# A change to a kernel

A Trainium2 kernel in raw Bass. Each change is traced through the code before it is run; then its result is given, and at the end why.

## The kernel

This version passes the check below. Parts that the changes do not touch are left out, as marked.

~~~python
from contextlib import ExitStack
import numpy as np
import concourse.bass as bass
from concourse import mybir
ALU = mybir.AluOpType
ACT = mybir.ActivationFunctionType
AX = mybir.AxisListType
F32 = mybir.dt.float32
F32R = mybir.dt.float32r
BF16 = mybir.dt.bfloat16
F16 = mybir.dt.float16
I32 = mybir.dt.int32
U32 = mybir.dt.uint32
P = 128
N = 625
R = 125
T = N // R
D = 512
# ... lines 19 to 38 left out
BLOCKS = (2 * N - E) // P + E
# ... lines 40 to 62 left out
PARTS = {1: (("a", 0), ("a", 1), ("y", 0), ("y", 1)),
         3: (("a", 0), ("g", 0), ("a", 1), ("g", 1), ("y", 0), ("a", 2), ("g", 2), ("y", 1), ("y", 2))}
STREAMS = {1: {"a": (("a", 0), ("a", 1)), "y": (("y", 0),), "z": (("y", 1),)},
# ... lines 66 to 71 stand in the diff
        self.eng, self.sem, self.n = eng, sem, base
    def __call__(self, ins):
        ins.then_inc(self.sem, 1)
        self.n = self.n + 1
    def sync(self):
        self.eng.wait_ge(self.sem, self.n)
def graph_network(nc, A, out):
    ctx = ExitStack()
    with ctx:
        sems = {}
        def S(name):
            if name not in sems:
                sems[name] = ctx.enter_context(nc.semaphore(name))
            return sems[name]
        def sb(name, shape, dt=F32):
            t = ctx.enter_context(nc.sbuf_tensor("sb_" + name, shape, dt))
            start[name] = nc.sbuf_base - 4 * int(np.prod(shape[1:]))
            return t
        start = {}
        def rounded(name, at, n):
            return nc.alloc_sbuf_tensor_at(f"sb_{name}_r{at}_{n}", [P, n], F32R, offset=start[name] + 4 * at)[:]
        bank = ctx.enter_context(nc.psum_tensor("bank", [P, 8, 512], F32))
        X = sb("X", [R, T, D])
# ... lines 95 to 114 left out
        dinvb = sb("dinvb", [P, N])
# ... lines 116 to 118 left out
        st = sb("st", [P, 8, 6])
# ... lines 120 to 142 left out
        nblk = sb("nblk", [P, 3, E])
        slot = sb("slot", [R, T, E])
# ... lines 145 to 150 stand in the diff
        m8 = sb("m8", [R, T, 8])
        i8 = sb("i8", [R, T, 8], U32)
# ... lines 153 to 155 left out
        W = sb("W", [P, 17408])
        rA = sb("rA", [P, T * D])
        rB = sb("rB", [P, T * D])
        rC = sb("rC", [P, C * N])
# ... lines 160 to 162 left out
        def rows(r):
            return r[0:R, 0:T * D].rearrange("p (t d) -> p t d", t=T)
        def feats(r, at=0):
            return r[:, at:at + C * N].rearrange("p (c n) -> p c n", c=C)
        QR, KR = rows(rA), rows(rB)
        QT, KT = feats(rC), feats(rDE)
        V = rDE[0:R, C * N:C * N + T * D].rearrange("p (t h d) -> p t h d", t=T, h=H)
        OT = feats(rB)
        YT = feats(rC)
        MT, HB = feats(rA), feats(rB)
        HC, X1T = feats(rC), feats(rDE)
# ... lines 174 to 176 left out
        PT = rA[0:R, 0:4 * N].rearrange("p (b t n) -> p b t n", b=4, t=T)
        RT = rF[:, 0:N]
        hg = rF[:, 0:2 * 376].rearrange("p (b n) -> p b n", b=2)
        hsH, hsL = (rounded(name, at, 2 * 376).rearrange("p (b n) -> p b n", b=2) for name, at in (("rF", 752), ("rB", 1264)))
        xH = {r: rounded(name, 0, C * N).rearrange("p (c n) -> p c n", c=C) for r, name in ((0, "XT"), (2, "rC"))}
        gx = [rounded(name, 0, C * N).rearrange("p (c n) -> p c n", c=C) for name in ("XN", "rA")]
        xL = gx[0]
        gw_hi = [rounded(name, 0, C * D) for name in ("rF", "rB")]
# ... lines 185 to 194 left out
        combH, combL = (rounded("rB", at, N)[0:E] for at in (0, 632))
        CB = rDE[:, 0:E * N].rearrange("p (e n) -> p e n", e=E)
        MASK = rG[0:R, :].rearrange("p (t n) -> p t n", t=T)
        unlinked = dinvb[0:R, :]
        CM = rvec[0:R].rearrange("p k d -> p (k d)")[:, 0:N]
        OH = rA[0:R, 0:4 * 640].bitcast(BF16).rearrange("p (s k n) -> p s k n", s=4, k=2)
        iota16 = rB[0:R, 0:320].bitcast(F16)
        idxi = rB[0:R, 320:320 + 2 * ET].bitcast(I32)
        idxf = rB[0:R, 480:480 + 2 * ET]
        count = rB[0:R, 640:640 + ET]
        sums = [b[0:R, at:at + T * NH] for b, at in ((rG, 0), (rF, 0), (rB, 900))]
        quot = [b[0:R, at:at + T * NH] for b, at in ((rDE, E * P), (rDE, E * P + T * NH), (rC, D))]
        cmx = rB[:, 1280:1280 + N]
        rcntb = rG[:, 700:700 + N]
        SQ = rF[0:R, 0:2 * D].rearrange("p (b n) -> p b n", b=2)
        BS = rA[0:R, 0:T * BASES].rearrange("p (t n) -> p t n", t=T)
        XW = rows(rA)
        AG = rB[0:R, 0:T * BASES].rearrange("p (t n) -> p t n", t=T)
        CV = rC[0:R, 0:4 * D].rearrange("p (b n) -> p b n", b=4)
# ... lines 214 to 216 left out
        def basis(eng, dst, t, b):
            return eng.tensor_tensor(dst.rearrange("p (h f) -> p h f", h=H),
                                     AG[:, t, b * DH:(b + 1) * DH].unsqueeze(1).broadcast_to([R, H, DH]),
                                     WGT[:, t].rearrange("p (h b) -> p h b", h=H)[:, :, b:b + 1].broadcast_to([R, H, DH]), ALU.mult)
        def mat(at, k, n):
            return W[:, at:at + k * n].rearrange("p (c n) -> p c n", c=k)
        Wl, Wr = mat(0, C, D), mat(2048, C, D)
        Wq, Wk, Wv, Wo = (mat(4096 + 2048 * i, C, D) for i in range(4))
        Wf1, Wf2 = mat(16384, C, P), W[:, 16896:17408]
        Wb, Wres = mat(0, C, BASES), mat(1024, C, D)
        W3 = mat(3072, C, D)
        M0 = [12288 + 1024 * e if e < 4 else 1024 * (e - 4) for e in range(E)]
# ... lines 229 to 235 stand in the diff
        dinvd = rG[0:R, 0:N].rearrange("p (t n) -> p t n", t=T)
# ... lines 237 to 242 stand in the diff
        both = pieces("rA", 0, 2) + pieces("rB", 0, 2) + pieces("XT", 0, 2) + pieces("rG", 4 * D, 1)
        space = {1: both + pieces("rDE", 640, 4) + pieces("W", 5120, 3) + pieces("XN", 0, 2),
                 3: both + pieces("AT", 0, 3) + pieces("rvec", 0, 2) + pieces("XN", 0, 2)}
        ring = {}
        for r in STREAMS:
            at = 0
            for name, k in SLOTS[r].items():
                ring[r, name] = [(space[r][at + 2 * i], space[r][at + 2 * i + 1]) for i in range(k)]
                at += 2 * k
# ... lines 252 to 257 left out
        def before(r, name):
            return 0 if r == 1 else BLOCKS * 2 * len(STREAMS[1][name])
        def split(r, p, h, b, kind):
            name = WHERE[r][p][0]
            return S(f"w_{kind}_{name}"), nth(r, p, h, b) + before(r, name)
        def used(r, p, b):
            return split(r, p, 1, b, "used")
        def low(eng, r, p, b, src):
            for h in range(2):
                hi, lo = half(r, p, h)
# ... lines 268 to 274 stand in the diff
        M1 = F1 // P
        biases = rDE[:, 4736:4736 + BLOCKS * M1].rearrange("p (b m) -> p b m", b=BLOCKS)
        bprod = rG[:, 0:BLOCKS * M1 * E].rearrange("p (b m e) -> p b m e", b=BLOCKS, m=M1)
        def part(i):
            return W[:, 2048 * i:2048 * (i + 1)] if i < 8 else rDE[:, 2560:2560 + 2048]
# ... lines 280 to 284 left out
        NORM = 6
        def step(s, causal):
# ... lines 287 to 293 stand in the diff
        LN = [16 * k if k < 2 else 16 * (k - 1) + 4 for k in range(9)]
        RT_ACT = {0: 0, 1: 5, 2: 8, 3: 13}
# ... lines 296 to 303 left out
        def soft(r, q):
            at = (M2 if r == 2 else M0)[q // 2] + D * (q % 2)
            return W[:, at:at + D], wH[q % 4], rounded("W", at, D)
        WL = {(r, q): soft(r, q) for r in (0, 2) for q in range(2 * E)}
        PLACE = {r: {p: i + (4 if r == 1 else 0) for i, p in enumerate(PARTS[r])} for r in PARTS}
        block = ctx.enter_context(nc.Block())
        def with_layers(sp):
            names = ("g_q_full", "g_k_full", "g_v_full", "g_wo_full")
            counts = (8, 8, 5, 8)
            def load(layer, after_first):
                for i in range(4):
                    if after_first:
                        sp.wait_ge(S(names[i]), layer * counts[i])
                    sp.dma_start(W[:, 4096 + 2048 * i:6144 + 2048 * i],
                                 A["w_g"][bass.ds(layer, 1), :, i].rearrange("l p n -> (l p) n")).then_inc(S(f"ld_g{i}"), 16)
                if after_first:
                    sp.wait_ge(S("g_w2_full"), layer * 8)
                sp.dma_start(W[:, 16384:17408], A["w_gf"][bass.ds(layer, 1)].rearrange("l p n -> (l p) n")).then_inc(S("ld_gf"), 16)
# ... lines 322 to 324 left out
                sp.dma_start(lvec[:], A["lvec"][bass.ds(layer, 1)].rearrange("l p n -> (l p) n")).then_inc(S("ld_lvec"), 16)
# ... lines 326 to 328 left out
        def blocks(sp, r, src):
            def weights(p, b, e, new):
                if new is not None:
                    sp.wait_ge(*split(r, p, 1, b - 1, "lo"))
                sp.dma_start(part(PLACE[r][p]), src[e, PARTS[r].index(p)],
                             cond=None if new is None else new > 0).then_inc(S(f"ld{r}_{p[0]}{p[1]}"), 16)
            def nodes(b):
                if not (isinstance(b, int) and b == 0):
                    sp.wait_ge(S("b_xt"), b + X0[r])
                sp.dma_start(xblk, XS[b * P:(b + 1) * P] if isinstance(b, int) else XS[bass.ds(b * P, P)]).then_inc(S("ld_xb"), 16)
            def expert(b):
                at = slice(b, b + 1) if isinstance(b, int) else bass.ds(b, 1)
                return sp.value_load(ebi[0:1, 0, at], min_val=0, max_val=E - 1)
            def changed(b):
                if isinstance(b, int) and b == 0:
                    return None
                at = slice(b, b + 1) if isinstance(b, int) else bass.ds(b, 1)
                return sp.value_load(ebi[0:1, 1, at], min_val=0, max_val=1)
# ... lines 347 to 353 left out
                return e, new
            sp.wait_ge(S("sl_vec"), SLOT_OPS * (r // 2 + 1))
# ... lines 356 to 362 stand in the diff
                    weights(p, 0, e, None)
                nodes(1)
                body1(1, e, None)
                with sp.Fori(2, BLOCKS) as b:
                    body1(b, expert(b - 1), changed(b - 1))
                weights(("y", 1), BLOCKS - 1, expert(BLOCKS - 1), changed(BLOCKS - 1))
# ... lines 369 to 372 left out
            with sp.Fori(1, BLOCKS) as b:
# ... lines 374 to 376 left out
                        nodes(b + 1)
                    weights(p, b, e, new)
# ... lines 379 to 386 stand in the diff
            sp.dma_start(gw[:], A["gw"]).then_inc(S("ld_small"), 16)
            sp.dma_start(rbias[:], A["rbias"].to_broadcast([P, RBW])).then_inc(S("ld_small"), 16)
            sp.dma_start(b2[:], A["b2"][0]).then_inc(S("ld_b2"), 16)
            for i in range(4):
                sp.dma_start(W[:, 4096 + 2048 * i:6144 + 2048 * i], A["w_a0"][:, i]).then_inc(S(f"ld_a0_{i}"), 16)
            sp.dma_start(W[:, 12288:16384].rearrange("p (e n) -> p e n", e=4),
                         A["w_m0"][0:4].rearrange("e p n -> p e n")).then_inc(S("ld_m0a"), 16)
            sp.wait_ge(S("h_full"), 8)
            sp.dma_start(W[:, 0:4096].rearrange("p (e n) -> p e n", e=4),
# ... lines 396 to 403 left out
            sp.dma_start(W[:, 0:3072], A["w_l2"]).then_inc(S("ld_l23"), 16)
            sp.dma_start(W[:, 3072:5120], A["w_l3"]).then_inc(S("ld_l23"), 16)
# ... lines 406 to 422 stand in the diff
            c(pool.memset(ident[:], 0.0))
            c(pool.memset(ones[:], 1.0))
            c(pool.memset(TRI[:], 1.0))
            c(pool.memset(LT[:], 1.0))
            c(pool.iota(THR[:], [[0, E], [P, PER]], base=0, channel_multiplier=0, allow_small_or_imprecise_dtypes=True))
            c(pool.iota(iota_b[:], [[1, BLOCKS]], base=0, channel_multiplier=0, allow_small_or_imprecise_dtypes=True))
            c(pool.memset(half8[:], -0.5))
# ... lines 430 to 435 stand in the diff
            c.sync()
            c(pool.affine_select(out=ident[:], in_=ident[:], compare_op=ALU.not_equal, fill=1.0,
                                 base=0, pattern=[[-1, P]], channel_multiplier=1))
            c(pool.affine_select(out=SELf, in_=SELf, compare_op=ALU.not_equal, fill=1.0,
                                 base=0, pattern=[[-1, E], [0, P]], channel_multiplier=1))
            c(pool.affine_select(out=CM[:, N - R:N], in_=CM[:, N - R:N], compare_op=ALU.is_ge, fill=NEG,
                                 base=0, pattern=[[-1, R]], channel_multiplier=1))
            c(pool.affine_select(out=TRI[:], in_=TRI[:], compare_op=ALU.is_gt, fill=0.0,
                                 base=0, pattern=[[1, R]], channel_multiplier=-1))
            c(pool.affine_select(out=LT[:], in_=LT[:], compare_op=ALU.is_gt, fill=0.0,
                                 base=0, pattern=[[1, E], [-1, E]], channel_multiplier=0))
            c.sync()
            c(pool.tensor_copy(SEL[:], SELf))
            assert c.n == CONSTS
# ... lines 450 to 454 left out
            def row_gains(before, k):
                for t in range(T):
                    pool.wait_ge(S("normed"), before + t + 1)
                    pool.tensor_tensor(XN[:, t], XN[:, t], rvec[0:R, k], ALU.mult).then_inc(S("rows_pool"), 1)
# ... lines 459 to 474 stand in the diff
                c(pool.tensor_tensor(sums[g], sums[g], quot[g], ALU.subtract))
            c.sync()
# ... lines 477 to 486 left out
            c = Chain(pool, S("msk_done"))
            for t in range(T):
                c(pool.tensor_scalar(unlinked, MASK[:, t], -1.0, NEG, ALU.is_lt, ALU.mult))
# ... lines 490 to 495 left out
            for t in range(T):
                pool.tensor_tensor(X[:, t], X[:, t], rvec[0:R, 1], ALU.add).then_inc(S("rows_pool"), 1)
# ... lines 498 to 505 left out
            for t in range(T):
                c = Chain(pool, S("l2_half"), 3 * t)
# ... lines 508 to 527 left out
        def _(pe):
# ... lines 529 to 723 left out
            def second_biases():
# ... lines 725 to 729 left out
                for t in range(T):
                    pe.matmul(bank[0:R, 3 + t, :], combT[:, t * R:(t + 1) * R], b2[:], start=True, stop=True).then_inc(S("b2_full"), 1)
            def block_loop(r):
                n = CH[r]
                def product(p, b, dst, high, low, opens, closes):
                    for h in range(2):
                        w_hi, w_lo = (x.rearrange("p (k n) -> p k n", k=2) for x in half(r, p, h))
                        pe.wait_ge(*split(r, p, h, b, "hi"))
# ... lines 738 to 740 left out
                        pe.wait_ge(*split(r, p, h, b, "lo"))
                        for k in range(2):
                            mm = pe.matmul(dst, high[2 * h + k], w_lo[:, k], start=False, stop=(closes and h == 1 and k == 1))
                        mm.then_inc(split(r, p, h, b, "used")[0], 1)
                def first(name, j, b):
                    c = b * n + j
                    if (name, j) == ("a", 0):
                        pe.wait_ge(S("b_xbt"), b + (B0[r] + 1))
                        pe.wait_ge(S("b_xbl"), b + (B0[r] + 1))
# ... lines 750 to 762 left out
                def second(j, b):
                    if j == 0 and not (isinstance(b, int) and b == 0):
                        pe.wait_ge(S("st_y"), b + B0[r])
# ... lines 766 to 769 left out
                def nodes(b):
                    pe.wait_ge(S("ld_xb"), b * 16 + (16 * X0[r] + 16))
                    for k in range(C):
                        mm = pe.transpose(bank[:, 6, k * P:(k + 1) * P], xblk[:, k * P:(k + 1) * P], ident[:])
                    mm.then_inc(S("b_xt"), 1)
# ... lines 775 to 802 left out
                with pe.Fori(2, BLOCKS) as b:
                    body(b, b - 1)
                turn(n - 1, BLOCKS - 1)
# ... lines 806 to 811 stand in the diff
                    n = T * g + k - 8
                    if first and n >= 0:
# ... lines 814 to 817 left out
            for g, (lo, hi) in enumerate(EDGE_GROUPS):
# ... lines 819 to 825 left out
            pe.wait_ge(S("consts"), CONSTS)
            pe.wait_ge(S("edge_vec"), EDGE_PREP + 6)
            for i, (lo, hi) in enumerate(HALVES):
# ... lines 829 to 834 left out
            for j, (m, lo, hi) in enumerate(GROUPS):
# ... lines 836 to 839 left out
            for j, (m, lo, hi) in enumerate(GROUPS):
                n = hi - lo + (hi - lo) % 2
                for i, (w, x) in enumerate(((swr, sx), (swl, sm))):
# ... lines 843 to 988 left out
        def _(act):
            def copy_feats(dst, full, done, fbase, dbase, scale=None):
                for t in (1, 3):
                    act.wait_ge(full, fbase + t + 1)
                    act.activation(dst[:, :, t * R:(t + 1) * R], bank[:, t, 0:C * R].rearrange("p (c n) -> p c n", c=C),
                                   ACT.Copy, scale=1.0 if scale is None else scale).then_inc(done, 1)
# ... lines 995 to 1000 left out
            def exps(base, causal, last_values):
# ... lines 1002 to 1006 left out
                def turned(u):
# ... lines 1008 to 1012 left out
                    act.activation(PT[:, u % 4, 0:nb, :], pt, ACT.Copy).then_inc(S("at_pt"), 1)
                def weights(g):
# ... lines 1015 to 1017 left out
                    act.activation(rdenT, bank[:, 6 + g % 2, 256:256 + 2 * R], ACT.Copy).then_inc(S("at_rb"), 1)
# ... lines 1019 to 1029 left out
            def router(r):
# ... lines 1031 to 1035 left out
                act.activation(combT[:, 0:500], bank[0:E, 1, 0:500], ACT.Copy).then_inc(S("rt_act"), 1)
                act.activation(combT[:, 500:N], bank[0:E, 2, 0:R], ACT.Copy).then_inc(S("rt_act"), 1)
                if r == 1:
                    return
                act.activation(combH[:, 0:500], bank[0:E, 1, 0:500], ACT.Copy).then_inc(S("rt_act"), 1)
                act.activation(combH[:, 500:N], bank[0:E, 2, 0:R], ACT.Copy).then_inc(S("rt_act"), 1)
                for e in range(E):
                    for i, (lo, hi) in enumerate(HALVES):
                        g = 2 * e + i
                        act.wait_ge(S("rt_spread"), 2 * E * (r // 2) + g + 1)
                        act.activation(CB[:, e, lo:hi], bank[:, (7, 3, 4)[g % 3], 0:hi - lo], ACT.Copy).then_inc(S("rt_cb"), 1)
            def soft_high(r, q):
# ... lines 1048 to 1052 left out
                act.activation(WL[r, q][1], WL[r, q][0], ACT.Copy).then_inc(S("mw_hi"), 1)
            def mixture(r, bcol):
                for u in range(UNITS + 1):
# ... lines 1056 to 1062 left out
                    if u >= 1:
# ... lines 1064 to 1068 left out
                        act.activation(hsH[:, v % 2, 0:hi - lo], hg[:, v % 2, 0:hi - lo], ACT.Copy).then_inc(S("mo_hh"), 1)
                    if u % 2 == 0 and 2 <= u < UNITS:
                        for q in (u + 1, u + 2):
                            if q < 2 * E:
                                soft_high(r, q)
            def block_loop(r):
# ... lines 1075 to 1081 stand in the diff
                        name = WHERE[r][p][0]
                        last = nth(r, p, h, b) - SLOTS[r][name]
                        if not (isinstance(last, int) and last <= 0):
                            act.wait_ge(S(f"w_used_{name}"), last + before(r, name))
                        act.activation(half(r, p, h)[0], part(PLACE[r][p])[:, HALF * h:HALF * (h + 1)],
                                       ACT.Copy).then_inc(split(r, p, h, b, "hi")[0], 1)
                def nodes(b):
                    act.wait_ge(S("b_xt"), b + (X0[r] + 1))
                    if not (isinstance(b, int) and b == 0):
                        act.wait_ge(*used(r, STREAMS[r]["a"][-1], b - 1))
                    act.activation(xbh.rearrange("p c n -> p (c n)"), bank[:, 6, :], ACT.Copy).then_inc(S("b_xbt"), 1)
                def silu(j, b):
# ... lines 1094 to 1096 left out
                    if not (isinstance(before, int) and before <= 0):
                        act.wait_ge(S("b_h"), before + C0[3])
                    act.activation(act_s[:, j % 2], bank[:, j % 2, :], ACT.Silu).then_inc(S("b3_s"), 1)
                def hidden(j, b):
# ... lines 1101 to 1107 left out
                                           bias=m1b[:, 4 * j + i:4 * j + i + 1]).then_inc(S("b1_relu"), 1)
                        act.wait_ge(S("b1_relu"), c * 4 + 4)
                        src = act_s[:, j % 2]
# ... lines 1111 to 1119 stand in the diff
                    hidden(0, before)
                    if further is not None:
# ... lines 1122 to 1153 left out
                if r == 1:
# ... lines 1155 to 1157 left out
                    with act.Fori(3, BLOCKS) as b:
                        body1(b, b - 1, b - 2)
                    behind1(BLOCKS - 1, BLOCKS - 2)
                else:
                    body3(0, None)
                    with act.Fori(1, BLOCKS) as b:
                        body3(b, b - 1)
                    silu(2, BLOCKS - 1)
                    high(("y", 2), BLOCKS - 1)
                hidden(n - 1, BLOCKS - 1)
                output(BLOCKS - 1)
            act.wait_ge(S("consts"), CONSTS)
            for g, (lo, hi) in enumerate(EDGE_GROUPS):
                act.wait_ge(S("oh_used"), 4 * hi)
                for k in range(T):
                    src = bank[0:R, (T * g + k) % 8, 0:NH]
                    act.activation(sums[g][:, k * NH:(k + 1) * NH], src, ACT.Copy).then_inc(S("cnt_a"), 1)
                    if hi == ROUNDS:
                        ins = act.activation(quot[g][:, k * NH:(k + 1) * NH], src, ACT.Identity, scale=1 / PACK, bias=below[:, 0:1])
                    else:
# ... lines 1178 to 1184 stand in the diff
                act.activation(sx[0][:, c], XT[:, c], ACT.Copy).then_inc(S("mx_hi"), 1)
            act.wait_ge(S("ld_l0"), 16)
            act.activation(swr[0], Wr, ACT.Copy).then_inc(S("mw_hi"), 1)
            act.activation(swl[0], Wl, ACT.Copy).then_inc(S("mw_hi"), 1)
            for j, (m, lo, hi) in enumerate(GROUPS):
                act.wait_ge(S("agg_done"), j + 1)
                act.activation(sm[0][:, m, lo:hi], MT[:, m, lo:hi], ACT.Copy).then_inc(S("mx_hi"), 1)
            act.wait_ge(S("ld_small"), 48)
            for j, (m, lo, hi) in enumerate(GROUPS):
# ... lines 1194 to 1205 left out
            def values(t, b):
                act.wait_ge(S("kvq_full"), 2 * T + t + 1)
                act.activation(V[:, t], bank[0:R, b, :].rearrange("p (h d) -> p h d", h=H),
                               ACT.Copy).then_inc(S("kvq_done"), 1)
            for g in range(2 * T):
                i, t = divmod(g, T)
                act.wait_ge(S("kvq_full"), g + 1)
                act.activation((QR, KR)[i][:, t], bank[0:R, g % 8, :], ACT.Copy).then_inc(S("kvq_done"), 1)
# ... lines 1214 to 1222 left out
            for j, (m, lo, hi) in enumerate(GROUPS):
                act.wait_ge(S("wo0_full"), j + 1)
                act.activation(xH[0][:, m, lo:hi], bank[:, j, 0:hi - lo], ACT.Copy).then_inc(S("mx_hi"), 1)
                act.activation(YT[:, m, lo:hi], bank[:, j, 0:hi - lo], ACT.Copy).then_inc(S("wo0_done"), 1)
# ... lines 1227 to 1231 left out
            with act.Fori(0, LAYERS) as layer:
                act.wait_ge(S("g_bq"), layer + 1)
                for j, (m, lo, hi) in enumerate(GROUPS):
# ... lines 1235 to 1239 left out
                    if j < 2:
                        for c in (2 * j, 2 * j + 1):
                            act.activation(gx[0][:, c], XT[:, c], ACT.Copy).then_inc(S("mx_hi"), 1)
                    elif j in (2, 4):
                        i = j // 2 - 1
                        act.wait_ge(S(f"ld_g{i + 1}"), layer * 16 + 16)
                        act.activation(gw_hi[i], (Wk, Wv)[i].rearrange("p c n -> p (c n)"), ACT.Copy).then_inc(S("mw_hi"), 1)
                def values(t, b):
                    act.wait_ge(S("g_v_full"), layer * 5 + t + 1)
                    act.activation(V[:, t], bank[0:R, b, :].rearrange("p (h d) -> p h d", h=H),
                                   ACT.Copy).then_inc(S("g_v_done"), 1)
# ... lines 1251 to 1268 left out
            for t in range(T):
                act.activation(BS[:, t], bank[0:R, t, 0:BASES], ACT.Copy, scale=dinvr[:, t:t + 1]).then_inc(S("bs_done"), 1)
            for t in range(T):
                act.activation(dinvd[:, t], ident[0:R, 0:R], ACT.Copy, scale=dinvr[:, t:t + 1]).then_inc(S("bs_done"), 1)
# ... lines 1273 to 1280 left out
            for k in range(C):
                act.activation(xH[2][:, k], XT[:, k], ACT.Copy).then_inc(S("mx_hi"), 1)
# ... lines 1283 to 1287 left out
            for b, lo, hi in ((5, 0, 4 * R), (6, 4 * R, N)):
                act.activation(dinvb[:, lo:hi], bank[:, b, 0:hi - lo], ACT.Copy).then_inc(S("xw_done"), 1)
            feats(8, XT)
            for t in range(T):
                act.wait_ge(S("xw_full"), t + 1)
                act.activation(XW[:, t], bank[0:R, t, :], ACT.Copy, scale=dinvr[:, t:t + 1]).then_inc(S("xw_done"), 1)
# ... lines 1294 to 1298 left out
        def _(dve):
# ... lines 1300 to 1460 left out
            def slots(r):
# ... lines 1462 to 1467 left out
                pick = etmp.rearrange("p (k t e) -> p k t e", k=2, t=T)
                c(dve.tensor_reduce(chosen, bank[:, 0, 128:128 + T * E].rearrange("p (t e) -> p e t", t=T), AX.X, ALU.add))
# ... lines 1470 to 1472 left out
                c(dve.tensor_reduce(nblk[:, 0], more, AX.X, ALU.add))
                c.sync()
                c(dve.tensor_tensor(sums, nblk[:, 0].unsqueeze(1).broadcast_to([P, E, E]), LT[:], ALU.mult))
                c.sync()
                c(dve.tensor_reduce(nblk[:, 1], sums, AX.X, ALU.add))
                c.sync()
                c(dve.scalar_tensor_tensor(out=slot[:], in0=nblk[0:R, 1].unsqueeze(1).broadcast_to([R, T, E]), scalar=float(P),
                                           in1=rank, op0=ALU.mult, op1=ALU.add))
                c.sync()
                c(dve.tensor_tensor(pick, EQ[:], slot[:].unsqueeze(1).broadcast_to([R, 2, T, E]), ALU.mult))
                c.sync()
                c(dve.tensor_reduce(sl[:], pick, AX.X, ALU.add))
                c.sync()
                c(dve.tensor_copy(slu[:], sl[:]))
                c(dve.tensor_tensor(nblk[:, 2], nblk[:, 0], nblk[:, 1], ALU.add))
                c.sync()
                c(dve.tensor_tensor(btmp, bcast(iota_b[:], E), nblk[:, 2].unsqueeze(1).broadcast_to([P, BLOCKS, E]), ALU.is_ge))
                c.sync()
                c(dve.tensor_reduce(eb[:, 0], btmp, AX.X, ALU.add))
                c.sync()
                c(dve.tensor_scalar(eb[:, 0], eb[:, 0], float(E - 1), None, ALU.min))
                c.sync()
                c(dve.tensor_tensor(eb[:, 1, 1:], eb[:, 0, 1:], eb[:, 0, 0:BLOCKS - 1], ALU.not_equal))
                c.sync()
                c(dve.tensor_copy(ebi[:, 0], eb[0:1, 0]))
                c(dve.tensor_copy(ebi[:, 1, 1:], eb[0:1, 1, 1:]))
# ... lines 1499 to 1507 stand in the diff
                    c(dve.tensor_tensor(bprod, btmp.unsqueeze(2).broadcast_to([P, BLOCKS, M1, E]),
                                        of_expert.unsqueeze(1).broadcast_to([P, BLOCKS, M1, E]), ALU.mult))
                    c.sync()
                    c(dve.tensor_reduce(biases, bprod, AX.X, ALU.add))
                    c.sync()
            def block_loop(r):
# ... lines 1514 to 1516 left out
                def nodes(b):
                    dve.wait_ge(S("b_xbt"), b + (B0[r] + 1))
                    dve.tensor_tensor(xbl.rearrange("p c n -> p (c n)"), bank[:, 6, :], xbh.rearrange("p c n -> p (c n)").bitcast(F32),
                                      ALU.subtract).then_inc(S("b_xbl"), 1)
                def hidden(j, b):
# ... lines 1522 to 1526 left out
                    if not (isinstance(before, int) and before <= 0):
# ... lines 1528 to 1530 left out
                    else:
                        ins = dve.tensor_tensor(hrow[:, j % 2], act_s[:, j % 2], bank[:, 2 + j % 2, :], ALU.mult)
# ... lines 1533 to 1537 left out
                def body1(b, before):
# ... lines 1539 to 1551 left out
                    at = slice(b, b + 1) if isinstance(b, int) else bass.ds(b, 1)
                    dve.tensor_copy(m1b[:], biases[:, at].rearrange("p b m -> p (b m)")).then_inc(S("m1b"), 1)
# ... lines 1554 to 1572 left out
                with dve.Fori(2, BLOCKS) as b:
                    body(b, b - 1)
                hidden(n - 1, BLOCKS - 1)
                if r == 1:
# ... lines 1577 to 1589 stand in the diff
                w, w_hi, w_lo = WL[r, q]
                dve.wait_ge(S("mw_hi"), MW[r] + q + 1)
                dve.tensor_tensor(w_lo, w, w_hi.bitcast(F32), ALU.subtract).then_inc(S("mw_lo"), 1)
            def mixture(r):
# ... lines 1594 to 1596 left out
                for u in range(UNITS + 1):
                    if u < UNITS:
                        lo, hi = HALVES[u % 2]
                        dve.wait_ge(S("mo_act"), UB[r] + u + 1)
                        dve.tensor_tensor(hg[:, u % 2, 0:hi - lo], hg[:, u % 2, 0:hi - lo], CB[:, u // 2, lo:hi],
                                          ALU.mult).then_inc(S("mo_hs"), 1)
# ... lines 1603 to 1612 left out
                c = Chain(dve, S("mo_out"), T * (r // 2))
                for t in range(T):
                    dve.wait_ge(S("mo_used"), UB[r] + UNITS - (1 if t < 3 else 0))
                    c(dve.tensor_tensor(X[:, t], X[:, t], bank[0:R, t, :], ALU.add))
                c.sync()
            c = Chain(dve, S("edge_vec"))
# ... lines 1619 to 1629 left out
            dve.wait_ge(S("consts"), CONSTS)
            def one_hots(s, tile):
                dve.tensor_scalar(OH[:, s, 0, 0:NE], iota16[:, 0:NE], idxf[:, tile(0)], None, ALU.is_equal).then_inc(S("oh_ready"), 1)
                dve.tensor_scalar(OH[:, s, 1, 0:NHE], iota16[:, 0:NHE], idxf[:, tile(ET)], count[:, tile(0)],
                                  ALU.is_equal, ALU.mult).then_inc(S("oh_ready"), 1)
# ... lines 1635 to 1678 left out
            for j, (m, lo, hi) in enumerate(GROUPS):
                dve.wait_ge(S("agg_full"), j + 1)
                dve.tensor_tensor(MT[:, m, lo:hi], bank[:, j, 0:hi - lo], rcntb[:, lo:hi], ALU.mult).then_inc(S("agg_done"), 1)
# ... lines 1682 to 1717 left out
            dve.tensor_scalar(empty[:], bank[0:R, 7, 0:T], 0.0, -NEG, ALU.is_equal, ALU.mult).then_inc(S("deg_vec"), 1)
# ... lines 1719 to 1752 left out
            with dve.Fori(0, LAYERS) as layer:
                dve.wait_ge(S("ld_lvec"), layer * 16 + 16)
                dve.tensor_scalar(bq8[:], lvec[:, LV["bq"]:LV["bq"] + C], float(DH) ** -0.5, None, ALU.mult).then_inc(S("g_bq"), 1)
# ... lines 1756 to 1774 left out
                for name, full, bias, res, base in (("1", "g_wo_full", "bo", XT, 8), ("2", "g_w2_full", "b2", X1T, 8)):
# ... lines 1776 to 1785 left out
                    for m in (1, 3):
                        dve.tensor_scalar((X1T, XT)[k][:, m], HC[:, m], bsc[:, m:m + 1], bsh[:, m:m + 1],
                                          ALU.mult, ALU.add).then_inc(S(f"g_x{name}v"), 1)
# ... lines 1789 to 1805 left out
            for t in range(T):
                dve.wait_ge(S("b2_full"), t + 1)
# ... lines 1808 to 1879 left out
def kernel(**inputs):
# ... lines 1881 to 1910 left out
    def parts(ins, w2, order):
        at = {}
# ... lines 1913 to 1931 left out
~~~

## The check

Each version is built for the chip and then run in the instruction-level simulator with its race detector on. The run must end, and the outputs must be finite and agree with the reference within bounds. A version can fail by a data race, a semaphore race, a deadlock, NaN or inf, wrong values, a read of memory that it has not written, or a refusal by the build. The simulator fills memory that was never written with NaN and refuses most reads of bytes that still belong to an earlier tile. The race detector takes semaphore waits and drains, with what follows from them, as order. Queue order serves between TensorE's matmuls and transposes, except in the row-tile case below; on another engine it does not order a compute instruction's write after an earlier compute instruction's read, whatever the distance. It also counts as data races, when nothing orders them, two engines on one PSUM bank and 32-partition quadrant, reads included; two matmuls from different row tiles of one tiling mode into one bank and quadrant; and two Pool instructions in which different Q7 cores both read or both write the same 16 partitions, the cores being counted from each operand's start partition. A wait on an engine's compute instruction covers its earlier compute instructions. Most reads of SBUF or PSUM bytes last written under another tensor's name are refused, padding included.

## Change 1, to the kernel above

~~~diff
--- before.py
+++ after.py
@@ -66,6 +66,7 @@
            3: {"a": (("a", 0), ("g", 0), ("a", 1), ("g", 1), ("a", 2), ("g", 2)), "y": (("y", 0), ("y", 1), ("y", 2))}}
 SLOTS = {1: {"a": 4, "y": 2, "z": 2}, 3: {"a": 4, "y": 3}}
 HALF = 1024
+LAST = {1: BLOCKS - 2, 3: BLOCKS - 1}
 WHERE = {r: {p: (s, 2 * i, 2 * len(ps)) for s, ps in STREAMS[r].items() for i, p in enumerate(ps)} for r in STREAMS}
 class Chain:
     def __init__(self, eng, sem, base=0):
@@ -145,6 +146,11 @@
         sl = sb("sl", [R, 2, T])
         slu = sb("slu", [R, 2, T], U32)
         wk = sb("wk", [R, 2, T])
+        wks = sb("wks", [R, 2, T])
+        sls = sb("sls", [R, 2, T])
+        slus = sb("slus", [R, 2, T], U32)
+        pairs = sb("pairs", [R, 2, T, 2])
+        paired = sb("paired", [P, 2, 2])
         eb = sb("eb", [P, 2, BLOCKS])
         ebi = sb("ebi", [1, 2, BLOCKS], I32)
         red = sb("red", [R, 3, T])
@@ -229,7 +235,10 @@
         M2 = [8192 + 1024 * e for e in range(E)]
         XS = nc.dram_tensor("slots_in", (P * (BLOCKS + 1), D), F32).ap()
         YS = nc.dram_tensor("slots_out", (P * BLOCKS, D), F32).ap()
+        PS = {r: nc.dram_tensor(f"slot_pairs{r}", (P * BLOCKS, 2), F32).ap() for r in (1, 3)}
         fill = rC[:, 0:D]
+        unpaired = rC[:, 2200:2200 + 2 * BLOCKS]
+        SELW = {BLOCKS - 1: W[:, 16384:16384 + N], BLOCKS - 2: dinvb[:, 0:N]}
         xblk = rC[:, 0:D]
         xbh, xbl = (rounded("rC", at, D).rearrange("p (c n) -> p c n", c=C) for at in (D, 3 * D))
         yblk = rC[:, 2 * D:3 * D]
@@ -237,6 +246,8 @@
         act_s = rF[:, 0:2 * D].rearrange("p (b n) -> p b n", b=2)
         hrow = rF[:, 2 * D:4 * D].rearrange("p (b n) -> p b n", b=2)
         hTh, hTl = (rounded("rG", at, 2 * D).rearrange("p (b n) -> p b n", b=2) for at in (0, 2 * D))
+        SC = {1: 32 * T, 3: 64 * T + 16 + 32 * T}
+        ST0 = {1: 0, 3: LAST[1]}
         B0, X0, C0 = {1: 0, 3: BLOCKS}, {1: 0, 3: BLOCKS + 1}, {1: 0, 3: BLOCKS * CH[1]}
         def pieces(buf, at, n):
             return [rounded(buf, at + HALF * i, HALF) for i in range(n)]
@@ -268,7 +279,9 @@
                 eng.wait_ge(*split(r, p, h, b, "hi"))
                 eng.tensor_tensor(lo, src[:, HALF * h:HALF * (h + 1)], hi.bitcast(F32),
                                   ALU.subtract).then_inc(split(r, p, h, b, "lo")[0], 1)
-        G = (rows(rA), rows(rB))
+        def spare(at):
+            return W[0:R, at:at + T * D].rearrange("p (t d) -> p t d", t=T)
+        G = {1: (spare(8192), spare(8192 + T * D)), 3: (spare(0), spare(T * D))}
         gtmp = rDE[:, 0:E * E]
         btmp = rDE[:, 256:256 + BLOCKS * E].rearrange("p (b e) -> p b e", e=E)
         etmp = rDE[0:R, 512:512 + 2 * T * E]
@@ -287,7 +300,7 @@
             t, h = divmod(s, H)
             return (T - 1 - t, h, (T - t) * R) if causal else (t, h, N)
         EDGE_PREP = 4
-        CONSTS = 20
+        CONSTS = 21
         NORMS = 8 + 2 * LAYERS
         POW = {"ln0": 1, "bn0": 2, "ln1": 3, "ln2": 4, "degr": 5, "q": 6, "k": 7, "ln3": 8, "lf": NORMS + 1, "ln4": NORMS + 2,
                "ln5": NORMS + 3, "l2": NORMS + 4, "ln6": NORMS + 5, "ln7": NORMS + 6, "bn3": NORMS + 7, "ln8": NORMS + 8}
@@ -356,7 +369,7 @@
             e = expert(0)
             for p in PARTS[r][:1]:
                 weights(p, 0, e, None)
-            sp.wait_ge(S("sc"), 16 * 2 * T * (r // 2 + 1))
+            sp.wait_ge(S("sc"), SC[r])
             nodes(0)
             if r == 1:
                 for p in PARTS[1][1:3]:
@@ -379,8 +392,10 @@
         @block.sync
         def _(sp):
             sp.dma_start(idxi, A["edges"]).then_inc(S("ld_idx"), 16)
-            sp.wait_ge(S("fill"), 1)
+            sp.wait_ge(S("fill"), 2)
             sp.dma_start(XS.rearrange("(b p) d -> p b d", p=P), fill.unsqueeze(1).broadcast_to([P, BLOCKS + 1, D])).then_inc(S("filled"), 16)
+            for r in (1, 3):
+                sp.dma_start(PS[r].rearrange("(p x) k -> p (x k)", p=P), unpaired).then_inc(S("filled"), 16)
             sp.dma_start(X[:], A["x"]).then_inc(S("ld_x"), 16)
             sp.dma_start(fvec[:], A["fvec"]).then_inc(S("ld_small"), 16)
             sp.dma_start(W[:, 0:4096], A["w_l0"]).then_inc(S("ld_l0"), 16)
@@ -406,17 +421,18 @@
             sp.wait_ge(S("rows_pool"), 2 * T)
             sp.dma_start(rvec[:], A["rvec2"].to_broadcast([P, 4, D])).then_inc(S("ld_rvec"), 16)
             blocks(sp, 1, A["w_m1"])
-            sp.wait_ge(S(f"gathered{T - 1}"), 32)
+            sp.wait_ge(S("add"), 3 * T)
             sp.dma_start(W[:, 8192:16384].rearrange("p (e n) -> p e n", e=8),
                          A["w_m2"].rearrange("e p n -> p e n")).then_inc(S("ld_m2"), 16)
             sp.dma_start(b2[:], A["b2"][2]).then_inc(S("ld_b2"), 16)
             blocks(sp, 3, A["w_m3"])
             for t in range(T):
-                sp.wait_ge(S("add"), 2 * T + 2 * t + 2)
+                sp.wait_ge(S("add"), 5 * T + t + 1)
                 sp.dma_start(out[:, t], X[:, t]).then_inc(S("stored"), 16)
             sp.wait_ge(S("stored"), 16 * T)
         @block.gpsimd
         def _(pool):
+            pool.memset(unpaired, -1.0).then_inc(S("fill"), 1)
             pool.memset(fill, 0.0).then_inc(S("fill"), 1)
             c = Chain(pool, S("consts"))
             c(pool.iota(iota16[:, 0:NE], [[1, NE]], base=0, channel_multiplier=0, allow_small_or_imprecise_dtypes=True))
@@ -430,6 +446,7 @@
             c(pool.memset(below[:, 0:1], 1 / 128 - 0.5))
             c(pool.memset(below[:, 1:2], PACK * (1 / 128 - 0.5)))
             c(pool.memset(below[:, 2:3], TINY))
+            c(pool.iota(pairs[:, :, :, 0], [[0, 2], [R, T]], base=0, channel_multiplier=1, allow_small_or_imprecise_dtypes=True))
             c(pool.memset(SELf, 0.0))
             c(pool.memset(CM, 0.0))
             c(pool.iota(iota8[:], [[1, E]], base=0, channel_multiplier=0, allow_small_or_imprecise_dtypes=True))
@@ -459,16 +476,35 @@
             def scatter(r):
                 pool.wait_ge(S("ln_vec"), LN[4 if r == 1 else 8] + 16)
                 pool.wait_ge(S("sl_vec"), SLOT_OPS * (r // 2) + 9)
-                pool.wait_ge(S("filled"), 16)
+                pool.wait_ge(S("filled"), 48)
                 for k in range(2):
                     for t in range(T):
                         pool.indirect_dma_start(out=XS, out_offset=bass.IndirectOffsetOnAxis(ap=slu[:, k, t:t + 1], axis=0),
                                                 in_=XN[:, t], in_offset=None).then_inc(S("sc"), 16)
-                pool.wait_ge(S("st"), 16 * (B0[r] + BLOCKS))
+                c = Chain(pool, S("consts"), CONSTS + (0 if r == 1 else 4))
+                own = range(LAST[r], BLOCKS)
+                pool.wait_ge(S("wk"), 6 if r == 1 else 15)
+                pool.wait_ge(S("sc"), SC[r])
+                for k in range(2):
+                    for t in range(T):
+                        pool.indirect_dma_start(out=PS[r], out_offset=bass.IndirectOffsetOnAxis(ap=slu[:, k, t:t + 1], axis=0),
+                                                in_=pairs[:, k, t], in_offset=None).then_inc(S("sc"), 16)
+                pool.wait_ge(S("sc"), SC[r] + 32 * T)
+                pool.dma_start(paired[:, 0:len(own)], PS[r][P * own[0]:].rearrange("(b p) k -> p b k", p=P)).then_inc(S("sc"), 16)
+                for b in own:
+                    c(pool.iota(SELW[b], [[1, N]], base=0, channel_multiplier=0, allow_small_or_imprecise_dtypes=True))
+                c.sync()
+                pool.wait_ge(S("sc"), SC[r] + 32 * T + 16)
+                for i, b in enumerate(own):
+                    c(pool.tensor_scalar(SELW[b], SELW[b], paired[:, i, 0:1], paired[:, i, 1:2], ALU.is_equal, ALU.mult))
+                pool.wait_ge(S("st"), 16 * (ST0[r] + LAST[r]))
+                pool.wait_ge(*split(r, ("a", 1), 1, BLOCKS - 1, "lo"))
+                if r == 1:
+                    pool.wait_ge(*split(r, ("y", 0), 1, BLOCKS - 1, "lo"))
                 for t in range(T):
                     for k in range(2):
-                        pool.indirect_dma_start(out=G[k][:, t], out_offset=None, in_=YS,
-                                                in_offset=bass.IndirectOffsetOnAxis(ap=slu[:, k, t:t + 1], axis=0)).then_inc(S(f"gathered{t}"), 16)
+                        pool.indirect_dma_start(out=G[r][k][:, t], out_offset=None, in_=YS[0:P * LAST[r]],
+                                                in_offset=bass.IndirectOffsetOnAxis(ap=slus[:, k, t:t + 1], axis=0)).then_inc(S(f"gathered{t}"), 16)
             c = Chain(pool, S("cnt_p"))
             for g in range(2):
                 pool.wait_ge(S("edge_vec"), EDGE_PREP + g + 1)
@@ -806,6 +842,15 @@
                 if r == 1:
                     second(0, BLOCKS - 1)
                 second(n - 1, BLOCKS - 1)
+                for b in range(LAST[r], BLOCKS):
+                    pe.wait_ge(S("st_y"), B0[r] + b + 1)
+                    if b == LAST[r]:
+                        pe.wait_ge(S("consts"), CONSTS + (4 if r == 1 else 6))
+                    for t in range(T):
+                        mm = pe.matmul(bank[0:R, (0, 1, 2, 3, 6)[t], :], SELW[b][:, t * R:(t + 1) * R], yblk if b == LAST[r] else xblk,
+                                       start=(b == LAST[r]), stop=(b == BLOCKS - 1))
+                        if b == BLOCKS - 1:
+                            mm.then_inc(S("b2_full"), 1)
             def edge_tile(g, s, ready, first=False, last=False):
                 pe.wait_ge(S("oh_ready"), ready)
                 for k in range(T):
@@ -1075,7 +1120,7 @@
                 n = CH[r]
                 def high(p, b):
                     if p == ("y", 0) and isinstance(b, int):
-                        act.wait_ge(S("sc"), 16 * 2 * T * (r // 2 + 1))
+                        act.wait_ge(S("sc"), SC[r])
                     for h in range(2):
                         if h == 0:
                             act.wait_ge(S(f"ld{r}_{p[0]}{p[1]}"), b * 16 + 16)
@@ -1111,9 +1156,16 @@
                     act.activation(hTh[:, j % 2], src, ACT.Copy).then_inc(S("b_ht"), 1)
                 def output(b):
                     act.wait_ge(*used(r, ("y", n - 1), b))
+                    own = isinstance(b, int) and b >= LAST[r]
+                    if own and b > LAST[r]:
+                        act.wait_ge(S("b_xt"), X0[r] + BLOCKS + 1)
+                        act.activation(xblk, bank[:, 7, :], ACT.Copy).then_inc(S("st_y"), 1)
+                        return
                     if not (isinstance(b, int) and b == 0):
-                        act.wait_ge(S("st"), b * 16 + 16 * B0[r])
+                        act.wait_ge(S("st"), b * 16 + 16 * ST0[r])
                     act.activation(yblk, bank[:, 7, :], ACT.Copy).then_inc(S("st_y"), 1)
+                    if own:
+                        return
                     act.wait_ge(S("st_y"), b + (B0[r] + 1))
                     act.dma_start(YS[b * P:(b + 1) * P] if isinstance(b, int) else YS[bass.ds(b * P, P)], yblk).then_inc(S("st"), 16)
                 def behind1(before, further):
@@ -1178,7 +1230,7 @@
                         ins = act.activation(quot[g][:, k * NH:(k + 1) * NH], src, ACT.Identity, bias=below[:, 1:2])
                     ins.then_inc(S("cnt_a"), 1)
             feats(0, XT)
-            act.wait_ge(S("filled"), 16)
+            act.wait_ge(S("filled"), 48)
             act.wait_ge(S("tr_v"), 3)
             act.wait_ge(S("tr_a"), 2)
             for c in range(C):
@@ -1499,9 +1551,15 @@
                 c(dve.tensor_tensor(pick, EQ[:], COMB[:].unsqueeze(1).broadcast_to([R, 2, T, E]), ALU.mult))
                 assert c.n == SLOT_OPS * (r // 2 + 1)
                 c.sync()
-                dve.tensor_reduce(wk[:], pick, AX.X, ALU.add).then_inc(S("wk"), 1)
+                c = Chain(dve, S("wk"), 0 if r == 1 else 9)
+                c(dve.tensor_reduce(wk[:], pick, AX.X, ALU.add))
+                c(dve.tensor_scalar(sls[:], sl[:], float(P * LAST[r] - 1), None, ALU.min))
+                c(dve.tensor_scalar(wks[:], sl[:], float(P * LAST[r]), None, ALU.is_lt))
+                c.sync()
+                c(dve.tensor_copy(slus[:], sls[:]))
+                c(dve.tensor_copy(pairs[:, :, :, 1], wk[:]))
+                c(dve.tensor_tensor(wks[:], wks[:], wk[:], ALU.mult))
                 if r == 1:
-                    c = Chain(dve, S("wk"), 1)
                     c(dve.tensor_tensor(btmp, bcast(eb[:, 0], E), iota8[:].unsqueeze(1).broadcast_to([P, BLOCKS, E]), ALU.is_equal))
                     c.sync()
                     of_expert = fvec[:, FV["m1_b1"]:FV["m1_b1"] + E * M1].rearrange("p (e m) -> p m e", e=E)
@@ -1577,13 +1635,21 @@
                     turned(0, BLOCKS - 1)
                 lows(("y", n - 1), BLOCKS - 1)
                 turned(n - 1, BLOCKS - 1)
-                dve.wait_ge(S("wk"), {1: 1, 3: 5}[r])
-                c = Chain(dve, S("add"), 2 * T * (r // 2))
+                dve.wait_ge(S("wk"), {1: 6, 3: 15}[r])
+                c = Chain(dve, S("add"), 3 * T * (r // 2))
+                for k in range(2):
+                    if k == 1:
+                        c.sync()
+                    for t in range(T):
+                        dve.wait_ge(S(f"gathered{t}"), 32 * (r // 2 + 1))
+                        c(dve.scalar_tensor_tensor(out=X[:, t], in0=G[r][k][:, t], scalar=wks[:, k, t:t + 1], in1=X[:, t],
+                                                   op0=ALU.mult, op1=ALU.add))
                 def add(t):
-                    dve.wait_ge(S(f"gathered{t}"), 32 * (r // 2 + 1))
-                    for k in range(2):
-                        c(dve.scalar_tensor_tensor(out=X[:, t], in0=G[k][:, t], scalar=wk[:, k, t:t + 1], in1=X[:, t],
-                                                   op0=ALU.mult, op1=ALU.add))
+                    if t == 0:
+                        c.sync()
+                    dve.wait_ge(S("b2_full"), T * (r // 2 + 1) + t + 1)
+                    c(dve.tensor_tensor(X[:, t], X[:, t], bank[0:R, (0, 1, 2, 3, 6)[t], :], ALU.add))
+                    if r == 1:
                         c.sync()
                 return add
             def soft_low(r, q):
~~~

### Trace

1. Hunks in diff order.
 - `LAST = {1: BLOCKS - 2, 3: BLOCKS - 1}`.
 - New SBUF tiles `wks`, `sls`, `slus`, `pairs`, `paired`.
 - New DRAM `PS[1]`, `PS[3]`; aliases `unpaired` (rC 2200 on) and `SELW` (W 16384 on, `dinvb`).
 - Tables `SC`, `ST0`; `G` moves from rA/rB to W; `CONSTS` 20 to 21.
 - sp: `fill` 2, `PS` fills, `SC[r]`, `add` counts.
 - Pool: memset, `pairs` iota, longer `scatter`.
 - PE: selection matmuls into banks 0,1,2,3,6, counted on `b2_full`.
 - ACT: `output` keeps the last blocks in SBUF; `filled` 48.
 - DVE: `wk` chain, early gather adds, `add(t)` from PSUM.

2. Sizes. `M2` ends at 16384 only with E = 8, so BLOCKS = 1242//128 + 8 = 17. LAST is 15 for r=1 and 16 for r=3. `SELW[16]` is W[16384:17009], inside 17408. `unpaired` is rC 2200..2234, inside 2500; `PS[r]` viewed as 128 x 34 matches it. The new SBUF tiles hold 40+40+40+80+16 = 216 bytes; the total cannot be formed from the printed lines.

3. Can anything overwrite `unpaired` before the fill DMAs end? `quot[2]` starts at rC 512; NH is not printed, but `sums[2]` at rB 900 limits T*NH to 1660, so it ends by 2172. ACT waits `filled` 48 before the `sx` copies, and 48 is the sum of three DMAs. The sp wait `fill` 2 covers both memsets.

4. `consts`. One more chained iota gives 21, matching the assert. r=1 adds two iotas and two `tensor_scalar`s: 25, and PE waits `CONSTS + 4`. r=3 starts at 25, adds two: 27, and PE waits `CONSTS + 6`. The iota is synced before the in-place `tensor_scalar`. The Trainium skill warns that consecutive Pool instructions are no barrier between Q7 cores; here `c.sync()` stands between them and every operand starts at partition 0.

5. `sc`. r=1: row scatters 160 = SC[1]; Pool waits that before issuing the pair scatters (320), waits 320, then loads `paired` (336) and waits. r=3: 336+160 = 496 = SC[3]. No partial count can satisfy a wait, since each group is drained before the next is issued. The `PS` scatter follows the `filled` wait; unused rows stay -1 and select nothing.

6. `wk`. r=1: three, sync, three (6), then btmp, bprod, biases: 9. r=3 begins at 9 and reaches 15. The waits are 6 and 15. `wks` and `wk` are read after the sync. `slus` and `pairs` are rewritten in r=3 only after DVE waited on r=1's gathers, which Pool issued after draining `sc`.

7. Gather into W: can it overwrite live weights? r=1 writes W 8192..13312, which is parts 4, 5 and some of 6: a0, a1, y0. Pool waits for the last low of a1 (stream a holds a0 first) and of y0. Each low waits its high, so ACT's read is covered too. r=3 writes W 0..5120: a0, g0 and part of a1; stream order a0, g0, a1 makes the one wait enough. The ring pieces at W 5120..8192 and the l2/l3 weights at 0..5120 in r=1 are untouched. Reload for m2 waits `add` 3T, after DVE's reads.

8. `st`. r=1 stores blocks 0..14: 240, and Pool waits 16*15. r=3 starts from ST0 = 15; block 16's copy waits 256+240 = 496, which is 31 stores. Gather reads `YS[0:P*LAST]` with indices clamped to the final row; all those rows are written. Do the kept blocks arrive as ints? `behind1(BLOCKS - 1, BLOCKS - 2)` and `output(BLOCKS - 1)` pass ints; the loops' register values stop at 14 (r=1) and 15 (r=3), assuming the partly hidden bodies output their last argument.

9. `xblk` as second output. The wait is `b_xt` 18; `X0[3] = BLOCKS + 1` shows r=1 transposes 18 node blocks, block 17 being the spare. That transpose is the last read of `xblk`, and its own load precedes it. `yblk` at rC 1024..1536 and `xblk` at 0..512 avoid `xbh` and `xbl`, and `yblk` and `xblk` are under rC's own name when PE reads them. `st_y` reaches 16 and 17 in r=1 and 34 in r=3, equal to PE's waits.

10. PSUM. PE writes banks 0,1,2,3,6 after `second(n-1, BLOCKS-1)`, so hidden-layer reads by ACT and DVE of those banks precede through the data. ACT meanwhile reads bank 7, a different bank. Bank 6's last readers finished before the spare transpose (r=1) or the first product (r=3). Each group has its own bank, with `start` once on block LAST. Operands are fp32 [128,125] and [128,512], one bank of output. Next users: `copy_feats` takes bank t per row tile, and DVE reads banks 0..3 at `add(t)` before tile t can be normalised; bank 6 is read at t = 4. Hidden PE lines bound this check.

11. `b2_full`. The wait is T+t+1 for r=1 and 2T+t+1 for r=3. Is a third group of T hidden for r=2? `second_biases` writes banks 3..7, and DVE first waits t+1 after the layers, where r=1's router leaves only `combT`. `mixture` evacuates through `mo_used`. One T group before r=1 fits: totals 5, 10, 15. The calls of `second_biases` are left out, so this closes by the printed waits only.

12. `add`. k=0 gives T, sync, k=1 gives 2T, then `add(t)` to 3T. r=3: 5T before the first `add`, and sp waits 5T+t+1. `add(0)` syncs before the in-place update. Each slot contributes once: `wks` is zero for slots at or past P*LAST, and the selection matrix covers exactly those with the node number t*R+p from the iota. XS leftovers in r=3 are finite, so zero weights stay harmless.

13. `dinvb` reuse in r=1: its mask role is over, and ACT rewrites the whole N columns after the r=2 copies, downstream of PE's reading. W 16384 on last held the layer feed-forward weights, consumed before the `ln_vec` wait.

14. Could it deadlock? Pool's late waits need only DVE lows and stores of earlier blocks; PE's need Pool's `consts`, issued before those waits; DVE's adds follow its last lows. No cycle appears.

15. Forecast: all counts agree and no fault is found. The riskiest access is the gather into W over weight parts, closed by `pool.wait_ge(*split(r, ("a", 1), 1, BLOCKS - 1, "lo"))` with the y0 wait beside it. Residual doubt lies in left-out waits on `b2_full`, `add` and bank reuse. A pass is expected.

Verdict before the run: it passes the check (chance of passing: 80 in 100).

### Result

The version passed the check. It also gave the right result on a Trainium2 chip.

## Why change 1 passed

A near version failed with a data race:

~~~text
RaceCondition: Single-core race (core 0)
WRITE(sb_rC) without proper synchronization with prior op READ(sb_rC) that updates filled to 48, but this WRITE only waited on filled >= 0. The prior op is SDMA packets on HWDGE queue of SP (qSPDynamicHW) engines 0,1,2,3,4,5,6,7,8,9,10,11,12,13,14,15 (#3 on engine 0).
Prior Instruction I-143 :  SP DMACopy out=[dt.float32@slot_pairs3_set:[[34, 128], [1, 34]]] in=[dt.float32@sb_rC_set+512:[[2500, 128], [1, 34]]] queue=qSPDynamicHW mode=Copy oob_is_err=True cce_op=AluOpType.bypass single_packet=False ant_dge_precooked=True  update:S[filled]+=16
[cut]
~~~

From that version to this one (the hunks that bear on the fault; 5 others are left out):

~~~diff
--- before.py
+++ after.py
@@ -238,5 +238,5 @@
         PS = {r: nc.dram_tensor(f"slot_pairs{r}", (P * BLOCKS, 2), F32).ap() for r in (1, 3)}
         fill = rC[:, 0:D]
-        unpaired = rC[:, D:D + 2 * BLOCKS]
+        unpaired = rC[:, 2200:2200 + 2 * BLOCKS]
         SELW = {BLOCKS - 1: W[:, 16384:16384 + N], BLOCKS - 2: dinvb[:, 0:N]}
         xblk = rC[:, 0:D]
~~~

The near version broke at the `PS` fill. Two SP DMAs read `unpaired` while the edge phase runs, and each adds 16 to `filled`. In that phase ACT writes `quot[2]`, which starts at rC 512 (`(rC, D)`), before it reaches `act.wait_ge(S("filled"), 48)`.

The near version had `unpaired = rC[:, D:D + 2 * BLOCKS]`, columns 512 to 546. Its message names the read: I-143, from `sb_rC_set+512`, 34 wide, into `slot_pairs3`, raising `filled` to 48. The write waited only for `filled >= 0`. The writing instruction is cut off; likely it is the `quot[2]` activation.

The passing line `unpaired = rC[:, 2200:2200 + 2 * BLOCKS]` puts the source at 2200 to 2234. `sums[2]`, at 900 in the 2560-wide rB, must fit T*NH columns, so T*NH is at most 1660 and `quot[2]` ends by 2172. The 2500-wide rC holds both. The later `sx` copies follow the wait for 48, the full count of three DMAs.

The deciding rule comes from the check and the message: a compute instruction's write over bytes that a DMA still reads needs its completion as order. The Trainium skill's DMA page agrees that only the full increment shows a DMA finished.

The trace in hindsight. The forecast was right. Step 3 decided it: it asked whether anything overwrites `unpaired` before the fills end, and bounded `quot[2]` at 512 + 1660 = 2172, below 2200. That is the near version's fault. Step 15 ranked the gather into W as riskier, though the near run broke at the fill source.

Recounted: BLOCKS 17, 216 bytes in the new tiles, `sc` 160, 320, 336, 496, `consts` 25 and 27, `wk` 6, 9, 15, `st` 240 and 496.

Steps 8, 10, 11 and 13 rested partly on left-out lines: the loop bodies' `output` calls, earlier bank readers, the `second_biases` calls and the uses of `dinvb`. The pass settles these doubts for the simulator; the chip run gave right values.

To carry over. When a DMA source is placed as a slice of a shared buffer, list each alias written before the first wait on that DMA's full count, and compare column ranges, bounding an unprinted width by the buffers that must hold it.
